# A change to a kernel

A Trainium2 kernel in raw Bass. Each change is traced through the code before it is run; then its result is given, and at the end why.

## The inputs

From the reference program:

~~~python
kernel_name = 'mk_gnn_preln_d1_gnn_r8_98e71b'
_drawn_inputs = setup_inputs
def setup_inputs(seed: int=0):
    np.random.seed(seed)
    _w = jnp.asarray
    def _rec_inputs():
        import jax
        import jax.numpy as jnp
        _gk = jax.random.key(seed)
        x = -0.0005121 + 1.001 * jax.random.normal(jax.random.fold_in(_gk, 1), (12500, 64), jnp.float32)
        _s = jax.random.randint(jax.random.fold_in(_gk, 2), (100000,), 0, 12500, jnp.int32)
        _d = jax.random.randint(jax.random.fold_in(_gk, 3), (100000,), 0, 12500, jnp.int32)
        _loop = jnp.arange(12500, dtype=jnp.int32)
        src = jnp.concatenate([_s, _d, _loop])
        dst = jnp.concatenate([_d, _s, _loop])
        _o = jnp.argsort(dst, stable=True)
        src = src[_o]
        dst = dst[_o]
        edge_weight1 = jax.random.uniform(jax.random.fold_in(_gk, 12), (212500, 1), jnp.float32, 0.0, 0.999999)
        return (x, src, dst, edge_weight1)
    x, src, dst, edge_weight1 = _rec_inputs()
    def _L0_gnn_setup():
        import jax, jax.numpy as jnp
        import numpy as np
        N_NODES = 6250
        N_EDGES = 100000
        NODE_NF = 64
        HIDDEN_NF = 128
        def _linear_params(key, fan_in, fan_out):
            kw, kb = jax.random.split(key)
            bound = 1.0 / np.sqrt(fan_in)
            W = jax.random.uniform(kw, (fan_in, fan_out), minval=-bound, maxval=bound, dtype=jnp.float32)
            b = jax.random.uniform(kb, (fan_out,), minval=-bound, maxval=bound, dtype=jnp.float32)
            return (W, b)
        key = jax.random.key(seed)
        ks = jax.random.split(key, 8)
        h = jax.random.normal(ks[0], (N_NODES, NODE_NF), dtype=jnp.float32)
        row = jax.random.randint(ks[1], (N_EDGES,), 0, N_NODES)
        col = jax.random.randint(ks[2], (N_EDGES,), 0, N_NODES)
        dist = jax.random.uniform(ks[3], (N_EDGES, 1), dtype=jnp.float32)
        eW1, eb1 = _linear_params(ks[4], 2 * NODE_NF + 1, HIDDEN_NF)
        eW2, eb2 = _linear_params(ks[5], HIDDEN_NF, HIDDEN_NF)
        nW1, nb1 = _linear_params(ks[6], HIDDEN_NF + NODE_NF, HIDDEN_NF)
        nW2, nb2 = _linear_params(ks[7], HIDDEN_NF, NODE_NF)
        return {'h': h, 'row': row, 'col': col, 'dist': dist, 'eW1': eW1, 'eb1': eb1, 'eW2': eW2, 'eb2': eb2, 'nW1': nW1, 'nb1': nb1, 'nW2': nW2, 'nb2': nb2}
    _L0_gnn_all = _L0_gnn_setup()
    _L0_gnn_in = {k: v for k, v in _L0_gnn_all.items() if k in ('eW1', 'eb1', 'eW2', 'eb2', 'nW1', 'nb1', 'nW2', 'nb2')}
    del _L0_gnn_all
    return {'x': x, 'src': src, 'dst': dst, 'edge_weight1': edge_weight1, 'L0_gnn_eW1': _L0_gnn_in['eW1'], 'L0_gnn_eb1': _L0_gnn_in['eb1'], 'L0_gnn_eW2': _L0_gnn_in['eW2'], 'L0_gnn_eb2': _L0_gnn_in['eb2'], 'L0_gnn_nW1': _L0_gnn_in['nW1'], 'L0_gnn_nb1': _L0_gnn_in['nb1'], 'L0_gnn_nW2': _L0_gnn_in['nW2'], 'L0_gnn_nb2': _L0_gnn_in['nb2']}
def setup_inputs(seed=0):
    import zlib
    import numpy as np
    out = dict(_drawn_inputs(seed))
    spreads = {}
    factors = {'edge_weight1': 43.543, 'L0_gnn_eb1': 2.706, 'L0_gnn_nb1': 4.602}
    for name, (base, spread) in spreads.items():
        noise = np.random.default_rng([zlib.crc32(name.encode()), seed]).standard_normal(out[name].shape)
        drawn = base * np.exp(spread * noise) if base else spread * noise
        out[name] = jnp.asarray(drawn.astype(out[name].dtype))
    for name, factor in factors.items():
        out[name] = (out[name] * factor).astype(out[name].dtype)
    return out
~~~

## The kernel

This version passes the check below. Parts that the changes do not touch are left out, as marked.

~~~python
import concourse.bass as bass
from concourse import mybir
from contextlib import ExitStack
N, NF, HF = 12500, 64, 128
E = 212500
P = 128
NB = (N + P - 1) // P
NPAD = NB * P
LAST = N - (NB - 1) * P
NBIN = NB + 1
C = 1664
LASTC = E - (P - 1) * C
GC = 4
SC = 32
NS = C // SC
LR = 4
R = 1 << LR
CHB = ((SC * P + NBIN * (R - 1)) // R + NBIN + P - 1) // P
# ... lines 19 to 33 stand in the diff
HC = SC // 2
# ... lines 35 to 38 left out
MARK = 0x4000
# ... lines 40 to 54 stand in the diff
    rows_d = rec_d[0:TRASH, :].rearrange("c (r w) -> (c r) w", w=4)
    q_d = nc.dram_tensor("q_d", (NPAD, HF), fp32).ap()
    hT_d = nc.dram_tensor("hT_d", (NF, NPAD + P), fp32).ap()
    u_d = nc.dram_tensor("u_d", (HF, NPAD), fp32).ap()
    with ExitStack() as ctx:
        def sb(name, shape, dt):
            return ctx.enter_context(nc.sbuf_tensor(name, shape, dt))
        def sem(name):
            return ctx.enter_context(nc.semaphore(name))
        iof = sb("iof", [P, P], fp32)
        iob = sb("iob", [P, P], bf16)
        pidx = sb("pidx", [P, 1], fp32)
        identf = sb("identf", [P, P], fp32)
        identb = sb("identb", [P, P], bf16)
        ones = sb("ones", [P, P], bf16)
# ... lines 70 to 81 stand in the diff
        W1ab = sb("W1ab", [NF, 2, HF], fp32)
        c_bc = sb("c_bc", [P, HF], fp32)
# ... lines 84 to 89 left out
        nb1c = sb("nb1c", [HF, 1], fp32)
# ... lines 91 to 97 left out
        AGG = BIG
# ... lines 99 to 103 left out
        AO = [part(o1 + k * GC * P // 2, GC * P // 2).bitcast(fp16).rearrange("p (c a) -> p c a", a=P) for k in range(4)]
        o1 += 2 * GC * P
        BV = [part(o1 + k * 4 * PW, 4 * PW).bitcast(fp16).rearrange("p (c n) -> p c n", n=PW) for k in range(3)]
# ... lines 107 to 109 left out
        HOT = SC * NBIN
        OHA = part(o1, HOT).bitcast(bf16)
        VTAIL = part(o1 + HOT, NPL * 5 * SC).bitcast(bf16)
        REC = [part(k * CW * 4, CW * 4) for k in range(4)]
# ... lines 114 to 119 stand in the diff
        NH = C // HC
# ... lines 121 to 124 left out
        HD = (NBIN + 15) // 16
# ... lines 126 to 131 left out
        CNT = scratch(HD, NH * 8).bitcast(fp16).rearrange("p (s l) -> p s l", l=16)
# ... lines 133 to 155 left out
        GA = sb("GA", [P, 4 * U * HF], fp32)
        used = [0]
        def ga(shape, dt):
            o, used[0] = used[0], used[0] + shape[1]
            assert used[0] <= 4 * U * HF
            t = GA[:, o:o + shape[1]]
            return t if dt == fp32 else t.bitcast(dt)
# ... lines 163 to 171 left out
        SI = ga([P, NS], fp32)
# ... lines 173 to 178 stand in the diff
        PX = ga([P, 2 * SC], i32)
        MSK = ga([P, NJ], i32)
        BITS = ga([P, CB2], i32)
# ... lines 182 to 220 stand in the diff
            o1 += cols
            assert o1 <= 3584
            return ED[:, o1 - cols:o1]
        SIDE = [ed(R * 4) for k in range(4)]
        XI, SJ, S1, AIX = ed(NS + 1), ed(NS), ed(NS), ed(NS).bitcast(i32)
# ... lines 226 to 232 stand in the diff
        BTt = [ed(2 * P).bitcast(bf16) for k in range(2)]
        assert o1 <= 3072
        SELC = ED[:, CH // 2:CH // 2 + 4 * CW].bitcast(bf16).rearrange("p (c b) -> p c b", b=CW)
        assert CH // 2 + 4 * CW <= CH
        banks = [ctx.enter_context(nc.psum_tensor(f"bk{i}", [P, 512], fp32)) for i in range(8)]
        TRb = banks[4][:, 256:512].bitcast(bf16)
        PZ = [banks[2 + k][:, 0:PW] for k in range(2)]
        DZ = [banks[2 + k][:, PW:PW + 3 * CHB] for k in range(2)]
        XTb = banks[6][:, 256:512].bitcast(bf16)
        TPb = banks[0][:, :].bitcast(bf16)[:, 0:512]
# ... lines 243 to 256 stand in the diff
        NW = 12
        def blocks(g, engine):
# ... lines 259 to 264 stand in the diff
        OFF = 2 * NU + 6
        NSLOT = NR + NU
# ... lines 267 to 270 left out
        when = {x: n for n, x in enumerate(x for x in map(step, range(NSLOT)) if x)}
# ... lines 272 to 283 left out
        def flip_at(t):
            for d in (2, 3):
                if t % 2 == OFF % 2 and bits_at(t - d) is not None:
# ... lines 287 to 293 stand in the diff
                t0 = 24 + 30 * q
# ... lines 295 to 302 left out
        def stage_out(e, q):
            e.wait_ge(s["ht"], 2 * (q + 1))
            e.dma_start(hT_d[:, q * CB * P:(q + 1) * CB * P], HT[q % 2][:, :]).then_inc(s_hq[q % 2], 16)
            if q == NCH - 1:
                e.dma_start(hT_d[:, NPAD:NPAD + P], HT[q % 2][:, 0:P]).then_inc(s_hq[q % 2], 16)
# ... lines 308 to 313 stand in the diff
            w, rows = size(c)
            return t[c * 512:c * 512 + w, :].rearrange("(p j) f -> p (j f)", j=4)
        @block.sync
        def _(e):
# ... lines 318 to 351 left out
            for t in range(32, OFF + 8 * (NS + 2)):
# ... lines 353 to 359 left out
                if (t - OFF - 23) % 8 == 0 and 0 <= q < NS:
                    side(q)
# ... lines 362 to 409 stand in the diff
        def _(e):
            e.memset(SRC[:, LASTC:C], NB * P).then_inc(s["ms"], 1)
            e.memset(DST[:, LASTC:C], 0).then_inc(s["ms"], 1)
            e.memset(TWv[:, LASTC:C], 0.0).then_inc(s["ms"], 1)
# ... lines 414 to 419 left out
            e.memset(onef[:, :], 1.0).then_inc(s["io"], 1)
            e.memset(epsc[:, :], EPS).then_inc(s["ep"], 1)
            iv = INI.rearrange("p (r w) -> p r w", w=4)
            e.memset(INI, 0).then_inc(s["cst"], 1)
            e.wait_ge(s["cst"], 1)
# ... lines 425 to 431 stand in the diff
            e.memset(BITS[:, :], 0).then_inc(s["cst"], 1)
# ... lines 433 to 459 left out
            for v in range(8 * (NS + 2) + 4):
# ... lines 461 to 464 left out
                for q, c in ((v // 8 - 1, v % 8 - 4), (v // 8 - 2, v % 8 + 4)):
                    if 0 <= q < NS and 0 <= c < CHB:
# ... lines 467 to 485 stand in the diff
            def link(ins):
                own[0] += 1
                ins.then_inc(s_v, 1)
                e.wait_ge(s_v, own[0])
# ... lines 490 to 495 left out
            e.tensor_scalar(iw, iw, 13, MARK << 16, ALU.logical_shift_left, ALU.bitwise_or).then_inc(s["ini"], 1)
# ... lines 497 to 594 left out
            def values(n):
# ... lines 596 to 604 left out
                elif n == 3:
                    e.wait_ge(s["ed"], 48)
                    e.tensor_single_scalar(DST, DST, MARK, op=ALU.bitwise_or).then_inc(s["vp"], 1)
                elif n == 4:
                    e.tensor_scalar(T32, TWI, LOW, MARK, ALU.bitwise_and, ALU.bitwise_or).then_inc(s["vp"], 1)
                elif n == 5:
# ... lines 611 to 626 stand in the diff
                link(e.tensor_scalar(dd[:, :], dd[:, :], cl[:, 1:2], None, ALU.mult))
                link(e.scalar_tensor_tensor(out=dl[:, :], in0=SI[:, :], scalar=cl[:, 2:3], in1=dd[:, :],
                                            op0=ALU.mult, op1=ALU.add))
                e.sem_inc(s["df"], 1)
# ... lines 631 to 686 left out
            def indexed(q):
# ... lines 688 to 704 stand in the diff
                X = XC[q % 2]
                nx = sum(16 * (1 + (r == NCH - 1)) for r in range(q % 2, q + 1, 2))
# ... lines 707 to 711 left out
                e.sem_inc(s["xm"], 1)
                if q == NCH - 3:
                    e.memset(X[:, CB - 1, :], 0.0).then_inc(s["ms"], 1)
            def norm2(q, _):
                e.wait_ge(s["rt"], q + 1)
                link(e.reciprocal(st[:, 3, :], st[:, 3, :]))
                e.sem_inc(s["rcp"], 1)
            node = node_steps(((0, 0, norm1), (0, 3, norm2)))
            e.wait_ge(s["zero"], 16 * 16)
            for t in range(NR + OFF + 4):
                v = t - OFF
# ... lines 723 to 729 stand in the diff
                    differences()
                elif 6 <= t <= 18 and t % 2 == 0:
# ... lines 732 to 740 left out
                if v >= 8 and v % 8 == 3:
# ... lines 742 to 749 stand in the diff
            cur = b2_bc
# ... lines 751 to 761 left out
            link(e.memset(AGG[:, 16 * CW:NPAD], 0.0))
# ... lines 763 to 831 stand in the diff
                t = XR[c % 6][0:rows, :]
# ... lines 833 to 852 stand in the diff
            def warm(bank=7):
                e.matmul(banks[bank][:, :], ones[:, :],
                         ones[:, :].rearrange("p (a b) -> p a b", a=1).broadcast_to([P, 4, P]), start=True, stop=True)
            for k in range(20):
                warm()
            ring = (0, 1, 3, 5, 6, 7)
# ... lines 859 to 992 left out
            for t in range(NR + OFF + 4):
# ... lines 994 to 1012 left out
                if 0 <= v < NR:
# ... lines 1014 to 1030 stand in the diff
                e.wait_ge(s["oh"], g + 1)
                ge(e, s["oT"], g)
                for u in range(tiles(g)):
                    last = e.transpose(TPb[:, u * P:(u + 1) * P], OHb[k][:, u, :], identb[:, :])
                last.then_inc(s["tp"], 1)
            def mB(g, k):
                vs = blocks(g, mybir.EngineType.PE)
                e.wait_ge(s["oT"], g + 1)
                e.wait_ge(s["st"], g + 1)
# ... lines 1040 to 1046 stand in the diff
                last.then_inc(s["z1"], 1)
# ... lines 1048 to 1057 left out
            def mD(g, k):
                e.wait_ge(s["e2"], g + 1)
                e.wait_ge(s["of"], g + 1)
                ge(e, s["ad"], (g - 1) * U + 1)
                for u in range(tiles(g)):
                    last = e.matmul(banks[6 + k % 2][:, u * P:(u + 1) * P], E2[k % 2][:, u * HF:(u + 1) * HF],
                                    OHf[k][:, u, :], start=True, stop=True)
# ... lines 1065 to 1071 stand in the diff
                e.matmul(banks[1][:, 0:P], nW1a[:, :], HU, start=True, stop=True).then_inc(s["um"], 1)
# ... lines 1073 to 1093 left out
                e.wait_ge(s["ad"], (FINAL + c) * U + tiles(FINAL + c) + 1)
# ... lines 1095 to 1129 left out
        def _(e):
# ... lines 1131 to 1231 left out
            def tcopy(g, k):
                e.wait_ge(s["tp"], g + 1)
                ge(e, s["z1"], g - 1)
                n = tiles(g) * P
                e.activation(OHT[k % 2][:, 0:n], TPb[:, 0:n], ACT.Copy).then_inc(s["oT"], 1)
                ge(e, s["ap"], g - 3)
                e.activation(OHf[k][:, 0:tiles(g), :], OHb[k][:, 0:tiles(g), :], ACT.Copy).then_inc(s["of"], 1)
            def silu1(g, k):
                e.wait_ge(s["z1"], g + 1)
                ge(e, s["z2"], g - 1)
                n = tiles(g) * P
                e.activation(E1[k % 2][:, 0:n], banks[2][:, 0:n], ACT.Silu, bias=eb1c[:, :]).then_inc(s["e1"], 1)
            def silu2(g, k):
                e.wait_ge(s["z2"], g + 1)
                ge(e, s["ap"], g - 1)
                n = tiles(g) * HF
                e.activation(E2[k % 2][:, 0:n], banks[4][:, 0:n], ACT.Silu).then_inc(s["e2"], 1)
            def load_h(i):
                e.dma_start(HU, hT_d[:, ds(i * P, P)]).then_inc(s["hl"], 16)
            def node_part(i):
                e.wait_ge(s["um"], i + 1)
# ... lines 1253 to 1304 stand in the diff
    import numpy as _np
# ... lines 1306 to 1317 left out
~~~

## The check

Each version is built for the chip and then run in the instruction-level simulator with its race detector on. The run must end, and the outputs must be finite and agree with the reference within bounds. A version can fail by a data race, a semaphore race, a deadlock, NaN or inf, wrong values, a read of memory that it has not written, or a refusal by the build. The simulator fills memory that was never written with NaN and refuses most reads of bytes that still belong to an earlier tile. The race detector takes semaphore waits and drains, with what follows from them, as order. Queue order serves between TensorE's matmuls and transposes, except in the row-tile case below; on another engine it does not order a compute instruction's write after an earlier compute instruction's read, whatever the distance. It also counts as data races, when nothing orders them, two engines on one PSUM bank and 32-partition quadrant, reads included; two matmuls from different row tiles of one tiling mode into one bank and quadrant; and two Pool instructions in which different Q7 cores both read or both write the same 16 partitions, the cores being counted from each operand's start partition. A wait on an engine's compute instruction covers its earlier compute instructions. Most reads of SBUF or PSUM bytes last written under another tensor's name are refused, padding included.

## Change 1, to the kernel above

~~~diff
--- before.py
+++ after.py
@@ -19,15 +19,24 @@
 CH = CHB * P
 CW = CHB * R
 U = 4
-NG = 440
-NT = NG * U
-TRASH = NT * P // R
+CPT = P // R
+NCK = E // R + NB
+NTL = (NCK + CPT - 1) // CPT
+NV = NTL + NB - 1
+NG = (NV + U - 1) // U
+BT16 = 16
+ND16 = (NTL + BT16 - 1) // BT16
+VR = 224
+NVR = (NV + VR - 1) // VR
+NFR = ((NTL + U - 1) // U + VR - 1) // VR
+RING = 256
+GR = 16
+TRASH = ND16 * BT16 * CPT
 SIDE0 = TRASH + NS * CH
-CPT = P // R
-assert E // R + NB * CPT <= NT * CPT
+assert NV == 1770 and NG == 443 and NTL == 1673
 NFC = N // 512
 LASTF = (N - NFC * 512) // 4
-assert NFC * 512 + 4 * LASTF == N and NG % 8 == 0
+assert NFC * 512 + 4 * LASTF == N
 EPS = 1e-5
 POSB = 13
 ND = 24 - POSB
@@ -40,15 +49,18 @@
 LOW = 0x1FFF
 ROWS = [2 * (j % NJ) + j // NJ for j in range(NBT)]
 CB2 = 16
-FINAL = (E // P + 3) // U
-TAIL = (FINAL + 1) // 8 * 8
 NF2 = NFC + 1
-assert (NG - 1) * U < E // P + NB <= NT and FINAL + NFC == NG - 1
+FINAL = NG - 1 - NFC
+TAIL = FINAL // 8 * 8
+def last_visit(b):
+    return (E // R + b) // CPT + b
+assert all(last_visit(min(4 * c + 3, NB - 1)) // U <= FINAL + c for c in range(NF2))
 def ge(eng, sem, val):
     if not isinstance(val, int) or val > 0:
         eng.wait_ge(sem, val)
 def gnn(nc, x, src, dst, ew, eW1, eb1, eW2, eb2, nW1, nb1, nW2, nb2, out):
     fp32, bf16, i32, fp16 = mybir.dt.float32, mybir.dt.bfloat16, mybir.dt.int32, mybir.dt.float16
+    i16 = mybir.dt.int16
     ALU, ACT, AX = mybir.AluOpType, mybir.ActivationFunctionType, mybir.AxisListType
     ds = bass.ds
     rec_d = nc.dram_tensor("rec_d", (SIDE0 + 4 * P, R * 4), fp32).ap()
@@ -70,12 +82,14 @@
         negb = sb("negb", [P, P], bf16)
         onef = sb("onef", [1, 1], fp32)
         Ls = sb("Ls", [P, P], bf16)
-        LATE = sb("LATE", [P, NT], i32)
+        LATE = sb("LATE", [P, 5 * NVR * VR // U], i32)
         BT = LATE[0:1, :]
+        VT = LATE[64:65, :]
+        FREE = LATE[96:97, :]
         LD = LATE[:, 0:ND * P // 2].bitcast(bf16).rearrange("p (k a) -> p k a", a=P)
         BK = LATE[:, ND * P // 2:(ND * P + C) // 2].bitcast(bf16)
         IO4 = LATE[:, (ND * P + C) // 2:(ND * P + C) // 2 + 2 * NBIN].bitcast(bf16).rearrange("p (b r) -> p b r", r=4)
-        assert (ND * P + C) // 2 + 2 * NBIN <= NT
+        assert (ND * P + C) // 2 + 2 * NBIN <= 5 * NVR * VR // U
         Um = sb("Um", [P, P], bf16)
         NMI = sb("NMI", [P, P], bf16)
         onesf = sb("onesf", [P, P], fp32)
@@ -114,6 +128,18 @@
         assert o1 + HOT + NPL * 5 * SC <= NPAD and 16 * CW <= C
         OHS = sb("OHS", [P, 2 * HOT], bf16)
         OH = [t.rearrange("p (u b r) -> p u b r", r=4, b=NBIN) for t in (OHA, OHS[:, :])]
+        MK = OHS[:, 3072:3072 + NVR * VR]
+        assert 3072 + NVR * VR <= 4864 and 4864 + 1024 <= 2 * HOT
+        oo = 0
+        def late(cols):
+            nonlocal oo
+            oo += 2 * cols
+            assert oo <= 3072
+            return OHS[:, oo - 2 * cols:oo].bitcast(fp32)
+        VM = [late(VR) for k in range(2)]
+        V1, V2 = late(VR // 2).bitcast(bf16), late(VR // 2).bitcast(bf16)
+        V3, VI = late(VR), late(VR).bitcast(i32)
+        WR, SH = late(P), late(P)
         TWv = P3all[:, 0:2 * C].bitcast(fp32)
         TWI = P3all[:, 0:2 * C].bitcast(i32)
         BKN, LO = (P3all[:, a * C:(a + 1) * C] for a in (2, 3))
@@ -173,6 +199,9 @@
         IDX = [ga([P, CHB], i32) for k in range(4)]
         cl = ga([P, 8], fp32)
         cli = ga([P, 1], i32)
+        vt = ga([P, 8 + NVR], fp32)
+        vti = ga([P, 2], i32)
+        vtb = ga([P, 1], fp32).bitcast(bf16)
         POS = [ga([P, 2 * SC], fp32) for k in range(2)]
         PI = ga([P, 2 * SC], i32)
         PA = ga([P, 2 * SC], i32)
@@ -182,39 +211,42 @@
         SELR = ga([P, GC * P], fp32).bitcast(bf16).rearrange("p (h k a) -> p h k a", h=2, a=P)
         CB = 7
         NCH = NB // CB
-        XC = [sb(f"XC{j}", [P, CB, NF], fp32) for j in range(2)]
-        XM = sb("XM", [P, CB, NF], fp32)
-        SQ = sb("SQ", [P, CB, NF], fp32)
-        H = [sb(f"H{j}", [P, CB, NF], fp32) for j in range(2)]
+        XN = sb("XN", [P, 6 * CB * NF], fp32)
+        XC0, XC1, XM, SQ, H0, H1 = (XN[:, j * CB * NF:(j + 1) * CB * NF].rearrange("p (b f) -> p b f", f=NF)
+                                    for j in range(6))
+        XC, H = [XC0, XC1], [H0, H1]
         st = sb("st", [P, 4, CB], fp32)
         b2s = XM[:, 0:3, :].rearrange("p a f -> p (a f)").bitcast(bf16).rearrange("p (q f) -> p q f", f=HF)
         b2r = SQ[:, 0:2, :].rearrange("p a f -> p (a f)")
-        HT = [sb(f"HT{j}", [NF, CB * P], fp32) for j in range(2)]
+        HTa = [sb(f"HT{j}", [P, CB * P], fp32) for j in range(2)]
+        HT = [t[0:NF, :] for t in HTa]
         QSall = sb("QS", [P, 2 * CB * HF], fp32)
         QS = [QSall[:, j * CB * HF:(j + 1) * CB * HF].rearrange("p (b f) -> p b f", f=HF) for j in range(2)]
         T32 = QSall[:, 0:C].bitcast(i32)
         BG = 4
         RW = [sb(f"RW{k}", [P, BG * U, 4], fp32) for k in range(2)]
-        LI = [sb(f"LI{k}", [P, BG * U], i32) for k in range(2)]
-        EW = [sb(f"EW{k}", [P, BG * U], i32) for k in range(2)]
-        IX = [sb(f"IX{k}", [P, BG * U], i32) for k in range(2)]
+        IX = HTa[1][:, 0:RING].bitcast(i32)
+        EW = HTa[1][:, RING:2 * RING]
+        LI = HTa[1][:, 2 * RING:2 * RING + RING // 2].bitcast(bf16)
         LOWS = [sb(f"LOWS{k}", [P, BG * U], i32) for k in range(2)]
-        G = [GA[:, k * HF:(k + 1) * HF] for k in range(4 * U)]
+        G = [GA[:, k * HF:(k + 1) * HF] for k in range(GR)]
+        GV = [XN[:, 1536 + k * HF:1536 + (k + 1) * HF] for k in range(2 * U)]
+        assert 1536 + 2 * U * HF <= 6 * CB * NF and GR == 4 * U
         OHb = [OHS[:, k * 512:(k + 1) * 512].rearrange("p (u a) -> p u a", a=P) for k in range(4)]
         OHT = [OHS[:, 2048 + k * 512:2048 + (k + 1) * 512] for k in range(2)]
         ED = sb("ED", [P, 8 * 512], fp32)
         OHf = [ED[:, k * 512:(k + 1) * 512].rearrange("p (u a) -> p u a", a=P) for k in range(4)]
         E1 = [ED[:, (4 + k) * 512:(5 + k) * 512] for k in range(2)]
         E2 = [ED[:, (6 + k) * 512:(7 + k) * 512] for k in range(2)]
-        UR = [OHS[:, 3072 + k * 1024:3072 + (k + 1) * 1024].bitcast(fp32) for k in range(3)] + [sb("UR", [P, 512], fp32)]
+        UR = [OHS[:, 4864:5888].bitcast(fp32), HTa[0][:, P:P + 512], sb("UR", [P, 512], fp32)[:, :]]
         F1 = [QSall[:, HF + k * 512:HF + (k + 1) * 512] for k in range(3)]
         OT = [sb(f"OT{k}", [NF, 512], fp32) for k in range(2)]
-        XR = [t[:, 0:4, :].rearrange("p a f -> p (a f)") for t in (XC[0], XC[1], XM, SQ, H[0], H[1])]
+        XR = [XN[:, k * 256:(k + 1) * 256] for k in range(6)]
         IOJ = ED[:, 0:CH // 2].bitcast(fp16)
-        IR = (NT + 15) // 16
+        IR = ND16 * BT16 // 16
         INI = ED[:, 3072:3072 + IR * 4]
         DCI = ED[:, CH:CH + CHB]
-        IOT = ED[:, 3584:3584 + NG]
+        IOT, IO8 = ED[:, 3584:3584 + VR], ED[:, 3584 + VR:3584 + 2 * VR]
         o1 = CH + CHB
         def ed(cols):
             nonlocal o1
@@ -226,7 +258,6 @@
         ee3 = ed(NS * 3 // 2).bitcast(bf16).rearrange("p (s k) -> p s k", k=3)
         lT = ed(NS)
         MM = ed(CH // 2 + 1).bitcast(bf16)
-        MT = ed(256).bitcast(bf16)
         T16 = [ed(SC * CB2 // 2) for k in range(2)]
         T16b = [t.bitcast(bf16).rearrange("p (c j) -> p c j", j=CB2) for t in T16]
         T16i = [t.bitcast(i32).rearrange("p (c j) -> p c j", j=CB2 // 2) for t in T16]
@@ -243,14 +274,14 @@
         HU = HT[0][:, 0:P]
         US = QS[0][:, 0, :]
         names = ("hl um uc us fa es sp bt pk oq sm cs rr hc cst io w ms ed edc o1 f1 cc lb tl tb df dq m mb o2 p2 tt cm bo vw cb tr tc dc da co vp xs x8 xt sl bv a1 so mm dd dr up rec ai sd0 sd1 sd2 sd3 acc ix "
-                 "xm sq h t1 ht pq p1 r1 r2 p2c p3 rcp ep dk qc fin htd qd ini scat0 scat1 scat2 scat3 "
+                 "xm sq h t1 ht pq p1 r1 r2 p2c p3 rcp ep dk qc fin htd qd ini scat0 scat1 scat2 scat3 va vb arr free "
                  "oh st ad tp z1 z2 ap oT of e1 e2 zero var rt hd fz fu ft fc fo fd outs one").split()
         s = {n: sem("s_" + n) for n in names}
         s_x = [sem(f"s_x{j}") for j in range(2)]
         s_hq = [sem(f"s_hq{j}") for j in range(2)]
         s_rec = [sem(f"s_rec{k}") for k in range(2)]
-        s_g = [sem(f"s_g{k}") for k in range(4 * U)]
-        s_fx = [sem(f"s_fx{k}") for k in range(4)]
+        s_g = [sem(f"s_g{k}") for k in range(GR)]
+        s_fx = [sem(f"s_fx{k}") for k in range(3)]
         s_fy = [sem(f"s_fy{k}") for k in range(6)]
         s_out = [sem(f"s_out{k}") for k in range(6)]
         s_v = sem("s_v")
@@ -259,6 +290,12 @@
             return nc.values_load_multi_w_load_instructions(
                 BT[0:1, ds(g * U, U)], engines=[engine], min_val=0, max_val=(NB - 1) * P,
                 skip_runtime_bounds_check_because="BT is clipped to them when it is made")[1]
+        def visits(g):
+            vs = nc.values_load_multi_w_load_instructions(
+                VT[0:1, 5 * g:5 * g + 5], engines=[mybir.EngineType.DVE], min_val=0, max_val=NTL,
+                skip_runtime_bounds_check_because="they are tile numbers, clipped when they are made")[1]
+            return [nc.s_assert_within(v, 0, RING - 1, skip_runtime_bounds_check_because="a tile's place in the ring")
+                    for v in vs[0:U]] + [vs[U] & 2047]
         block = ctx.enter_context(nc.Block())
         NU = 2 * SC // GC
         NR = NS // 2 * NU
@@ -287,7 +324,7 @@
                     return bits_at(t - d)
             return None
         def tiles(g):
-            return E // P + NB - (NG - 1) * U if isinstance(g, int) and g == NG - 1 else U
+            return NV - (NG - 1) * U if isinstance(g, int) and g == NG - 1 else U
         def node_steps(parts):
             at = {}
             for q in range(NCH):
@@ -308,6 +345,9 @@
             e.wait_ge(s["qc"], CB * (q + 1))
             e.dma_start(q_d[q * CB * P:(q + 1) * CB * P, :].rearrange("(b p) f -> p b f", p=P),
                         QS[q % 2][:, :, :]).then_inc(s_hq[q % 2], 16)
+        def tile_groups():
+            return rows_d.rearrange("(g u p) w -> p g u w", p=P, u=BT16)
+        ONSP = NF2 - 6
         def size(c):
             return (512, P) if c < NFC else (4 * LASTF, LASTF)
         def nodes(t, c):
@@ -362,48 +402,24 @@
             for k in range(4):
                 e.wait_ge(s[f"scat{k}"], 16 * CHB * (NS // 4))
             e.wait_ge(s["acc"], 16 * (NS + 1))
-            rg = rows_d.rearrange("(g u p) w -> p g u w", p=P, u=BG * U)
-            def load_rec(i, k):
-                ge(e, s["ix"], i * 2 + (k - 1))
-                e.dma_start(RW[k][:, :, :], rg[:, ds(i * 2 + k, 1), :, :].rearrange("p a u w -> p (a u) w"))\
+            rg = tile_groups()
+            for k in range(2):
+                e.dma_start(RW[k][:, :, :], rg[:, k:k + 1, :, :].rearrange("p a u w -> p (a u) w"))\
                  .then_inc(s_rec[k], 16)
-            for k in range(2):
-                load_rec(0, k)
-            with e.Fori(1, TAIL // (2 * BG)) as i:
-                for k in range(2):
-                    load_rec(i, k)
-            def load_u(c):
-                ge(e, s["fd"], c - 3)
-                w, rows = size(c)
-                e.dma_start(UR[c % 4][:, 0:w], u_d[:, c * 512:c * 512 + w]).then_inc(s_fx[c % 4], 16)
-            def load_nodes(c):
-                if c >= 6:
-                    e.wait_ge(s_out[c % 6], 16 * (c // 6))
-                w, rows = size(c)
-                e.dma_start(XR[c % 6][0:rows, :], nodes(x, c)).then_inc(s_fy[c % 6], 16)
-            def store(c):
+            e.wait_ge(s["bt"], NVR + NFR)
+            last = (NTL - 1) // 4 - 4
+            for t in range(NTL):
+                e.wait_ge(s_g[t % GR], 16 * (t // GR + 1))
+                e.sem_inc(s["arr"], 1)
+                j = t // 4 - 2
+                if t % 4 == 3 and 0 <= j <= last:
+                    f = e.value_load(FREE[0:1, j:j + 1], min_val=1, max_val=NG)
+                    e.wait_ge(s["st"], f)
+                    e.sem_inc(s["free"], 1)
+            for c in range(ONSP, NF2):
                 e.wait_ge(s["fo"], c + 1)
                 w, rows = size(c)
                 e.dma_start(nodes(out, c), XR[c % 6][0:rows, :]).then_inc(s_out[c % 6], 16)
-            left = list(range(TAIL // BG, NG // BG))
-            for b in left[:2]:
-                load_rec(b // 2, b % 2)
-            e.wait_ge(s["us"], 16 * NB)
-            for c in range(4):
-                load_u(c)
-            for c in range(5):
-                load_nodes(c)
-            for b in left[2:5]:
-                load_rec(b // 2, b % 2)
-            for c in range(NF2):
-                if c + 4 < NF2:
-                    load_u(c + 4)
-                if c == 4:
-                    for b in left[5:]:
-                        load_rec(b // 2, b % 2)
-                store(c)
-                if c + 5 < NF2:
-                    load_nodes(c + 5)
             for k in range(6):
                 e.wait_ge(s_out[k], 16 * ((NF2 - 1 - k) // 6 + 1))
         @block.gpsimd
@@ -425,7 +441,8 @@
             e.iota(iv[:, :, 1:2].bitcast(i32), pattern=[[1, IR], [0, 1]], base=0, channel_multiplier=97,
                    allow_small_or_imprecise_dtypes=True).then_inc(s["io"], 1)
             for t, pat, b0, cm in ((SI[:, :], [[CH, NS]], TRASH, 0), (DCI, [[P, CHB]], 0, 1),
-                                   (SJ, [[0, NS // 4], [P, 4]], SIDE0, 1), (IOT, [[1, NG]], 0, 0), (IOJ, [[1, CH]], 0, 0), (IO4[:, :, :], [[1, NBIN], [0, 4]], 0, 0)):
+                                   (SJ, [[0, NS // 4], [P, 4]], SIDE0, 1), (IOT, [[1, VR]], 0, 0), (IOJ, [[1, CH]], 0, 0), (IO4[:, :, :], [[1, NBIN], [0, 4]], 0, 0),
+                                   (IO8, [[CPT, VR]], 0, 0)):
                 e.iota(t, pattern=pat, base=b0, channel_multiplier=cm,
                        allow_small_or_imprecise_dtypes=True).then_inc(s["io"], 1)
             e.memset(PWR, 0.0).then_inc(s["cst"], 1)
@@ -467,19 +484,15 @@
                         scatter(q, c)
             e.wait_ge(s_hq[0], 32 * (NCH // 2))
             e.wait_ge(s_hq[1], 32 * (NCH // 2) + 16)
-            def gather(g):
-                k = g % 4
-                for u in range(tiles(g)):
-                    if u == 0:
-                        ge(e, s["z1"], g - 3)
-                    if u == 2 and g + 1 < NG and (g + 1) % BG == 0:
-                        e.wait_ge(s["ix"], (g + 1) // BG + 1)
-                    e.indirect_dma_start(G[k % 4 * U + u], None, q_d,
-                                         bass.IndirectOffsetOnAxis(ap=IX[g // BG % 2][:, k * U + u:k * U + u + 1], axis=0))\
-                     .then_inc(s_g[k % 4 * U + u], 16)
             e.wait_ge(s["ix"], 1)
-            for g in range(NG):
-                gather(g)
+            for t in range(NTL):
+                if t % 4 == 0 and t >= GR:
+                    e.wait_ge(s["free"], t // 4 - 3)
+                if t % BT16 == BT16 - 2 and t // BT16 + 1 < ND16:
+                    e.wait_ge(s["ix"], t // BT16 + 2)
+                e.indirect_dma_start(G[t % GR], None, q_d,
+                                     bass.IndirectOffsetOnAxis(ap=IX[:, t % RING:t % RING + 1], axis=0))\
+                 .then_inc(s_g[t % GR], 16)
         @block.vector
         def _(e):
             own = [0]
@@ -611,16 +624,13 @@
                     link(e.tensor_scalar(TWI, TWI, 13, LOW, ALU.logical_shift_right, ALU.bitwise_and))
                 else:
                     e.tensor_single_scalar(TWI, TWI, MARK, op=ALU.bitwise_or).then_inc(s["vp"], 1)
-            def block_tiles():
-                link(e.tensor_scalar(cli[:, :], XI[:, NS:NS + 1], float(CPT), None, ALU.add))
-                link(e.tensor_single_scalar(cli[:, :], cli[:, :], 7 - LR, op=ALU.arith_shift_right))
-                link(e.tensor_scalar(cl[:, 4:5], cli[:, :], cl[:, 1:2], None, ALU.mult))
+            def block_chunks():
+                link(e.scalar_tensor_tensor(out=cl[:, 4:5], in0=XI[:, NS:NS + 1], scalar=1.0, in1=cl[:, 1:2],
+                                            op0=ALU.add, op1=ALU.mult))
                 e.sem_inc(s["tl"], 1)
             def addresses():
                 e.wait_ge(s["tb"], 1)
                 link(e.tensor_copy(cl[:, 5:6], banks[4][:, 0:1]))
-                link(e.tensor_tensor(cl[:, 6:7], cl[:, 5:6], cl[:, 4:5], ALU.add))
-                link(e.tensor_scalar(cl[:, 5:6], cl[:, 5:6], float(CPT), None, ALU.mult))
                 link(e.tensor_scalar(dd[:, :], XI[:, 0:NS], cl[:, 5:6], None, ALU.add))
                 e.tensor_copy(AIX, dd[:, :]).then_inc(s["ai"], 1)
                 link(e.tensor_tensor(dd[:, :], dd[:, :], lbT[:, :], ALU.subtract))
@@ -688,17 +698,54 @@
                 e.wait_ge(s["up"], q + 1)
                 e.scalar_tensor_tensor(out=IDX[q % 4][:, :], in0=dsum[:, :], scalar=1.0, in1=DCI,
                                        op0=ALU.mult, op1=ALU.add).then_inc(s["dr"], 1)
-            def tile_blocks(k, half):
-                if half == 0:
-                    if k:
-                        link(e.tensor_scalar(cl[:, 6:7], cl[:, 6:7], -float(NG), None, ALU.add))
-                    e.tensor_scalar(MT[0:NB, 0:NG], IOT[0:NB, :],
-                                    cl[0:NB, 6:7], None, ALU.is_ge).then_inc(s["m"], 1)
-                else:
-                    e.wait_ge(s["mb"], k + 1)
-                    link(e.tensor_scalar(BT[0:1, k * NG:(k + 1) * NG], banks[0][0:1, 0:NG],
-                                         float(NB - 1), float(HF), ALU.min, ALU.mult))
-                    e.sem_inc(s["bt"], 1)
+            FT, STR, VS, WX, WY, FS = (vt[:, k:k + 1] for k in range(6))
+            RC = vt[:, 8:8 + NVR]
+            def visit_starts():
+                link(e.tensor_copy(vti[:, 0:1], cl[:, 5:6]))
+                link(e.tensor_single_scalar(vti[:, 1:2], vti[:, 0:1], 7 - LR, op=ALU.arith_shift_right))
+                link(e.tensor_copy(FT, vti[:, 1:2]))
+                link(e.scalar_tensor_tensor(out=STR, in0=FT, scalar=float(CPT), in1=cl[:, 5:6],
+                                            op0=ALU.mult, op1=ALU.is_lt))
+                e.tensor_copy(vtb[:, 0:1], STR)
+                link(e.tensor_scalar(SH, iof[:, :], cl[:, 0:1], None, ALU.is_equal))
+                e.sem_inc(s["va"], 1)
+            def visit_weights():
+                e.wait_ge(s["vb"], 1)
+                e.scalar_tensor_tensor(out=VS, in0=banks[0][:, 0:1], scalar=FT, in1=STR, op0=ALU.add, op1=ALU.add)
+                e.scalar_tensor_tensor(out=WX, in0=STR, scalar=float(CPT), in1=banks[0][:, 1:2], op0=ALU.mult, op1=ALU.add)
+                e.scalar_tensor_tensor(out=WY, in0=STR, scalar=float(CPT), in1=cl[:, 4:5], op0=ALU.mult, op1=ALU.add)
+                e.tensor_scalar(FS, FT, -3.0, 0.25, ALU.add, ALU.mult)
+                e.tensor_scalar(RC, IO8[:, 0:NVR], float(VR), cl[:, 3:4], ALU.mult, ALU.add)
+                e.tensor_scalar(WR[:, 0:32], pidx[:, 0:1].broadcast_to([P, 32]), 1.0, float(HF), ALU.is_ge, ALU.mult)
+                link(e.tensor_copy(WR[:, 32:P], STR.broadcast_to([P, 96])))
+                reached_visits(0)
+            def reached_visits(k):
+                first = VS if k < NVR else FS
+                e.tensor_scalar(VM[k % 2][0:NB, :], IOT[0:NB, :], float(VR * (k % NVR)), first[0:NB, :],
+                                ALU.add, ALU.is_ge).then_inc(s["m"], 1)
+            def visit_tables(k):
+                e.wait_ge(s["mb"], k + 1)
+                o = k * VR
+                e.scalar_tensor_tensor(out=V1, in0=IO8, scalar=RC[:, k:k + 1], in1=banks[1][:, 0:VR], op0=ALU.add, op1=ALU.is_ge)
+                link(e.scalar_tensor_tensor(out=V2, in0=IO8, scalar=RC[:, k:k + 1], in1=banks[1][:, VR:2 * VR],
+                                            op0=ALU.add, op1=ALU.is_lt))
+                e.tensor_tensor(MK[:, o:o + VR], V1, V2, ALU.mult)
+                e.tensor_copy(BT[0:1, o:o + VR], banks[0][0:1, 0:VR])
+                link(e.scalar_tensor_tensor(out=V3[64:65, :], in0=banks[0][64:65, 0:VR], scalar=-1.0,
+                                            in1=IOT[64:65, :], op0=ALU.mult, op1=ALU.add))
+                link(e.tensor_scalar(VI[64:65, :], V3[64:65, :], float(o), float(NTL - 1), ALU.add, ALU.min))
+                to = VT[0:1, 5 * (o // U):5 * ((o + VR) // U)].rearrange("p (g k) -> p g k", k=U + 1)
+                of = VI[64:65, :].rearrange("p (g k) -> p g k", k=U)
+                e.tensor_single_scalar(to[:, :, 0:U], of, RING - 1, op=ALU.bitwise_and)
+                link(e.tensor_scalar(to[:, :, U:U + 1], of[:, :, U - 1:U], 1.0, None, ALU.add))
+                e.sem_inc(s["bt"], 1)
+            def free_tables(k):
+                e.wait_ge(s["mb"], NVR + k + 1)
+                link(e.scalar_tensor_tensor(out=V3[96:97, :], in0=IOT[96:97, :], scalar=float(U),
+                                            in1=banks[0][96:97, 0:VR], op0=ALU.mult, op1=ALU.add))
+                link(e.tensor_scalar(VI[96:97, :], V3[96:97, :], float(U * VR * k + 7), None, ALU.add))
+                link(e.tensor_single_scalar(FREE[0:1, k * VR:(k + 1) * VR], VI[96:97, :], 2, op=ALU.arith_shift_right))
+                e.sem_inc(s["bt"], 1)
             def bc(t):
                 return t.rearrange("p (b f) -> p b f", f=1).broadcast_to([P, CB, NF])
             def norm1(q, _):
@@ -723,7 +770,7 @@
                 if t < NSLOT and step(t):
                     ranks(*step(t))
                 if t == 0:
-                    block_tiles()
+                    block_chunks()
                 elif t == 2:
                     addresses()
                 elif t == 4:
@@ -742,8 +789,19 @@
                     indexed(v // 8 - 1)
                 if 0 <= v < NR and v % 8 == 1:
                     reached(v // 8)
-                if NSLOT < t <= NSLOT + 12 and (t - NSLOT - 1) % 3 < 2:
-                    tile_blocks((t - NSLOT - 1) // 3, (t - NSLOT - 1) % 3)
+                if t == NSLOT + 1:
+                    e.wait_ge(s["io"], 13)
+                    visit_starts()
+                elif t == NSLOT + 3:
+                    visit_weights()
+                elif t >= NSLOT + 5 and (t - NSLOT - 5) % 2 == 0 and (t - NSLOT - 5) // 2 < NVR + NFR:
+                    k = (t - NSLOT - 5) // 2
+                    if k + 1 < NVR + NFR:
+                        reached_visits(k + 1)
+                    if k < NVR:
+                        visit_tables(k)
+                    else:
+                        free_tables(k - NVR)
                 for f, q, b in node.get(t, ()):
                     f(q, b)
             e.wait_ge(s["w"], 16 * 11)
@@ -763,69 +821,55 @@
             for k in range(4):
                 e.wait_ge(s[f"scat{k}"], 16 * CHB * (NS // 4))
             e.memset(AGG[:, 0:16 * CW], 0.0).then_inc(s["ad"], 1)
-            def decode(j, k, n, used=None):
+            def decode(j):
+                k, o = j % 2, j % GR * BT16
                 raw = RW[k].bitcast(i32)
-                e.wait_ge(s_rec[k], n * 16 + 16)
-                if used is not None:
-                    e.wait_ge(s["oh"], used)
-                    e.wait_ge(s["st"], used)
+                half = RW[k].rearrange("p u w -> p (u w)").bitcast(i16).rearrange("p (u w) -> p u w", w=8)
+                e.wait_ge(s_rec[k], 16 * (j // 2 + 1))
                 e.tensor_scalar(LOWS[k][:, :], raw[:, :, 2], 13, LOW, ALU.logical_shift_right, ALU.bitwise_and)\
                  .then_inc(s["dk"], 1)
-                e.tensor_scalar(LI[k][:, :], raw[:, :, 0], 19, 19, ALU.logical_shift_right, ALU.logical_shift_left)
+                e.tensor_single_scalar(LI[:, o:o + BT16].bitcast(i16), half[:, :, 1], 0x7FF8, op=ALU.bitwise_and)
                 e.wait_ge(s["dk"], j * 2 + 1)
                 e.scalar_tensor_tensor(out=LOWS[k][:, :], in0=raw[:, :, 3], scalar=LOW << 13, in1=LOWS[k][:, :],
                                        op0=ALU.bitwise_and, op1=ALU.bitwise_or).then_inc(s["dk"], 1)
-                e.tensor_scalar(IX[k][:, :], raw[:, :, 1], 13, MARK - 1, ALU.logical_shift_right, ALU.bitwise_and)
+                e.tensor_scalar(IX[:, o:o + BT16], raw[:, :, 1], 13, MARK - 1, ALU.logical_shift_right, ALU.bitwise_and)
                 e.wait_ge(s["dk"], j * 2 + 2)
-                e.scalar_tensor_tensor(out=EW[k][:, :], in0=raw[:, :, 0], scalar=13, in1=LOWS[k][:, :],
+                e.scalar_tensor_tensor(out=EW[:, o:o + BT16].bitcast(i32), in0=raw[:, :, 0], scalar=13, in1=LOWS[k][:, :],
                                        op0=ALU.logical_shift_left, op1=ALU.bitwise_or).then_inc(s["ix"], 1)
-            def build(g, k, j=None):
-                if j is not None:
-                    e.wait_ge(s["ix"], j + 1)
+            def build(g, lo):
+                if g % BG == 0:
+                    e.wait_ge(s["ix"], min(ND16, g // BG + 1))
                 ge(e, s["tp"], g - 3)
                 ge(e, s["of"], g - 3)
-                li = LI[k // BG][:, :].bitcast(fp32)
                 for u in range(tiles(g)):
-                    w = k % BG * U + u
-                    ins = e.tensor_scalar(OHb[k % 4][:, u, :], iob[:, :], li[:, w:w + 1], None, ALU.is_equal)
+                    v = g * U + u
+                    ins = e.tensor_scalar(OHb[g % 4][:, u, :], iob[:, :], LI[:, ds(lo[u], 1)], MK[:, v:v + 1],
+                                          ALU.is_equal, ALU.mult)
                 ins.then_inc(s["oh"], 1)
-            def weigh(i, k):
-                ew = EW[k // BG][:, :].bitcast(fp32)
-                for u in range(tiles(i * 8 + k)):
-                    w = k % BG * U + u
-                    e.wait_ge(s_g[k % 4 * U + u], i * 32 + (k // 4 * 16 + 16))
-                    ins = e.scalar_tensor_tensor(out=G[k % 4 * U + u], in0=c_bc[:, :], scalar=ew[:, w:w + 1],
-                                                 in1=G[k % 4 * U + u], op0=ALU.mult, op1=ALU.add)
+            def weigh(g, lo):
+                ge(e, s["z1"], g - 1)
+                e.wait_ge(s["arr"], lo[U])
+                for u in range(tiles(g)):
+                    ins = e.scalar_tensor_tensor(out=GV[g % 2 * U + u], in0=c_bc[:, :], scalar=EW[:, ds(lo[u], 1)],
+                                                 in1=GA[:, ds(lo[u] % GR * HF, HF)], op0=ALU.mult, op1=ALU.add)
                 ins.then_inc(s["st"], 1)
-            def add(g, k):
+            def add(g, at):
                 e.wait_ge(s["ap"], g + 1)
-                vs = blocks(g, mybir.EngineType.DVE)
-                for u, v in enumerate(vs[0:tiles(g)]):
+                for u in range(tiles(g)):
                     e.wait_ge(s["ad"], g * U + (u + 1))
-                    e.tensor_tensor(AGG[:, ds(v, P)], banks[6 + k % 2][:, u * P:(u + 1) * P],
-                                    AGG[:, ds(v, P)], ALU.add).then_inc(s["ad"], 1)
-            decode(0, 0, 0)
-            decode(1, 1, 0)
-            build(0, 0, 0)
-            for k in range(8):
-                build(k + 1, (k + 1) % 8, (k + 1) // BG if (k + 1) % BG == 0 else None)
-                weigh(0, k)
-                if k >= 2:
-                    add(k - 2, k % 4)
-                if k % BG == BG - 1:
-                    decode(2 + k // BG, k // BG, 1, k + 1)
-            with e.Fori(1, TAIL // 8) as i:
-                for k in range(8):
-                    build(i * 8 + (k + 1), (k + 1) % 8, i * 2 + (k + 1) // BG if (k + 1) % BG == 0 else None)
-                    weigh(i, k)
-                    add(i * 8 + (k - 2), k % 4)
-                    if k % BG == BG - 1:
-                        decode(i * 2 + (2 + k // BG), k // BG, i + 1, i * 8 + (k + 1))
+                    e.tensor_tensor(AGG[:, ds(at[u], P)], banks[6 + g % 2][:, u * P:(u + 1) * P],
+                                    AGG[:, ds(at[u], P)], ALU.add).then_inc(s["ad"], 1)
+            e.wait_ge(s["t1"], NCH)
+            e.wait_ge(s_hq[1], 32 * (NCH // 2) + 16)
+            decode(0)
+            decode(1)
+            now = visits(0)
+            build(0, now)
             def hidden(c):
                 w, rows = size(c)
                 e.wait_ge(s["fz"], c + 1)
-                e.wait_ge(s_fx[c % 4], 16 * (c // 4 + 1))
-                u = UR[c % 4][:, 0:w]
+                e.wait_ge(s_fx[c % 3], 16 * (c // 3 + 1))
+                u = UR[c % 3][:, 0:w]
                 e.tensor_tensor(u, banks[1][:, 0:w], u, ALU.add).then_inc(s["fa"], 1)
             def finish(c):
                 w, rows = size(c)
@@ -833,20 +877,22 @@
                 e.wait_ge(s_fy[c % 6], 16 * (c // 6 + 1))
                 e.wait_ge(s["ft"], c + 1)
                 e.tensor_tensor(t, banks[5][0:rows, 0:4 * NF], t, ALU.add).then_inc(s["fo"], 1)
-            for g in range(TAIL, FINAL + NF2 + 6):
+            for g in range(FINAL + NF2 + 6):
                 c = g - FINAL
                 if 0 <= c - 4 < NF2:
                     hidden(c - 4)
+                then = visits(g + 1) if g + 1 < NG else None
                 if g + 1 < NG:
-                    build(g + 1, (g + 1) % 8, (g + 1) // BG if (g + 1) % BG == 0 else None)
+                    build(g + 1, then)
                 if g < NG:
-                    weigh(g // 8, g % 8)
-                if g - 2 < NG:
-                    add(g - 2, (g - 2) % 4)
-                if g % BG == BG - 1 and g // BG + 2 < NG // BG:
-                    decode(g // BG + 2, g // BG % 2, g // (2 * BG) + 1, g + 1)
+                    weigh(g, now)
+                if 0 <= g - 2 < NG:
+                    add(g - 2, blocks(g - 2, mybir.EngineType.DVE))
+                if g % BG == BG - 1 and g // BG + 2 < ND16:
+                    decode(g // BG + 2)
                 if 0 <= c - 6 < NF2:
                     finish(c - 6)
+                now = then
         @block.tensor
         def _(e):
             e.wait_ge(s["io"], 5)
@@ -1014,17 +1060,26 @@
                     matchrow(v)
                 if t == NSLOT:
                     e.wait_ge(s["tt"], len(when))
-                if v - 2 < NR and t >= NSLOT:
+                if v - 2 < NR and NSLOT <= t < NSLOT + 4:
                     warm(1)
                     warm(1)
                 if 0 <= v - 2 < NR and (v - 2) % 8 == 7:
                     chunks((v - 2) // 8)
-                if NSLOT < t <= NSLOT + 12 and (t - NSLOT - 1) % 3 == 0:
-                    k = (t - NSLOT - 1) // 3
+                if t == NSLOT + 2:
+                    e.wait_ge(s["va"], 1)
+                    e.matmul(banks[0][:, 0:1], Ls[0:NB, :], vtb[0:NB, 0:1], start=True, stop=True)
+                    e.matmul(banks[0][:, 1:2], SH[0:NB, :], cl[0:NB, 4:5], start=True, stop=True).then_inc(s["vb"], 1)
+                elif t >= NSLOT + 4 and (t - NSLOT - 4) % 2 == 0 and (t - NSLOT - 4) // 2 < NVR + NFR:
+                    k = (t - NSLOT - 4) // 2
                     e.wait_ge(s["m"], k + 1)
-                    e.matmul(banks[0][0:1, 0:NG], ones[0:NB, 0:1],
-                             MT[0:NB, 0:NG],
-                             start=True, stop=True).then_inc(s["mb"], 1)
+                    ge(e, s["bt"], k)
+                    for j in range(4):
+                        warm(0)
+                    m = VM[k % 2][0:NB, :]
+                    if k < NVR:
+                        for j, w in enumerate((vt[0:NB, 3:4], vt[0:NB, 4:5])):
+                            e.matmul(banks[1][:, j * VR:(j + 1) * VR], w.broadcast_to([NB, P]), m, start=True, stop=True)
+                    e.matmul(banks[0][:, 0:VR], WR[0:NB, :], m, start=True, stop=True).then_inc(s["mb"], 1)
                 for f, q, b in node.get(t, ()):
                     f(q, b)
             def mA(g, k):
@@ -1040,7 +1095,7 @@
                 ge(e, s["e1"], g)
                 for u, v in enumerate(vs[0:tiles(g)]):
                     z = banks[2][:, u * P:(u + 1) * P]
-                    e.matmul(z, G[k * U + u], identf[:, :], is_transpose=True, start=True, stop=False)
+                    e.matmul(z, GV[k % 2 * U + u], identf[:, :], is_transpose=True, start=True, stop=False)
                     for q in range(3):
                         last = e.matmul(z, P3[q][:, ds(v, HF)], OHT[k % 2][:, u * P:(u + 1) * P],
                                         start=False, stop=(q == 2))
@@ -1065,7 +1120,7 @@
                 last.then_inc(s["ap"], 1)
             e.wait_ge(s["p3"], NB)
             e.wait_ge(s["qc"], NB)
-            e.wait_ge(s["bt"], 4)
+            e.wait_ge(s["bt"], NVR + NFR)
             def node_part(i):
                 e.wait_ge(s["hl"], i * 16 + 16)
                 ge(e, s["uc"], i)
@@ -1253,52 +1308,66 @@
                 ge(e, s["us"], i * 16)
                 e.activation(US, banks[1][:, 0:P], ACT.Copy).then_inc(s["uc"], 1)
                 e.wait_ge(s["uc"], i + 1)
-                e.dma_start(u_d[:, ds(i * P, P)], US).then_inc(s["us"], 16)
+                e.dma_start(u_d[:, i * P:(i + 1) * P], US).then_inc(s["us"], 16)
                 load_h(i + 1)
+            rg = tile_groups()
+            def load_rec(j):
+                e.wait_ge(s["ix"], j - 1)
+                e.dma_start(RW[j % 2][:, :, :], rg[:, j:j + 1, :, :].rearrange("p a u w -> p (a u) w"))\
+                 .then_inc(s_rec[j % 2], 16)
+            def load_u(c):
+                ge(e, s["fd"], c - 2)
+                w, rows = size(c)
+                e.dma_start(UR[c % 3][:, 0:w], u_d[:, c * 512:c * 512 + w]).then_inc(s_fx[c % 3], 16)
+            def load_nodes(c):
+                if c >= 6:
+                    e.wait_ge(s_out[c % 6], 16 * (c // 6))
+                w, rows = size(c)
+                e.dma_start(XR[c % 6][0:rows, :], nodes(x, c)).then_inc(s_fy[c % 6], 16)
+            def store(c):
+                e.wait_ge(s["fo"], c + 1)
+                w, rows = size(c)
+                e.dma_start(nodes(out, c), XR[c % 6][0:rows, :]).then_inc(s_out[c % 6], 16)
             e.wait_ge(s["w"], 16 * 11)
             e.wait_ge(s_hq[0], 32 * (NCH // 2))
             e.wait_ge(s_hq[1], 32 * (NCH // 2) + 16)
             load_h(0)
-            for k in range(4):
-                tcopy(k, k)
-                if k:
-                    silu2(k - 1, k - 1)
-                silu1(k, k)
-                if k == 0:
-                    node_part(0)
-            for lo, hi in ((1, NB), (NB, TAIL // 4)):
-                with e.Fori(lo, hi) as i:
-                    for k in range(4):
-                        g = i * 4 + k
-                        tcopy(g, k)
-                        silu2(i * 4 + (k - 1), (k - 1) % 4)
-                        silu1(g, k)
-                        if k == 0 and hi == NB:
-                            node_part(i)
-            e.wait_ge(s["hl"], 16 * (NB + 1))
-            e.wait_ge(s["us"], 16 * NB)
+            load_rec(2)
             def silu3(c):
                 w, rows = size(c)
                 e.wait_ge(s["fa"], c + 1)
                 ge(e, s["fu"], c - 2)
-                e.activation(F1[c % 3][:, 0:w], UR[c % 4][:, 0:w], ACT.Silu, bias=nb1c[:, :]).then_inc(s["fd"], 1)
+                e.activation(F1[c % 3][:, 0:w], UR[c % 3][:, 0:w], ACT.Silu, bias=nb1c[:, :]).then_inc(s["fd"], 1)
             def columns(c):
                 w, rows = size(c)
                 e.wait_ge(s["fu"], c + 1)
                 ge(e, s["ft"], c - 1)
                 e.activation(OT[c % 2][:, 0:w], banks[3][0:NF, 0:w], ACT.Identity, bias=nb2c[:, :]).then_inc(s["fc"], 1)
-            for g in range(TAIL, FINAL + NF2 + 5):
+            for g in range(FINAL + NF2 + 7):
                 c = g - FINAL
                 if g < NG:
                     tcopy(g, g % 4)
-                if g - 1 < NG:
+                if 0 <= g - 1 < NG:
                     silu2(g - 1, (g - 1) % 4)
                 if g < NG:
                     silu1(g, g % 4)
+                if g % 4 == 0 and g // 4 < NB:
+                    node_part(g // 4)
+                if g % 4 == 1 and g // 4 + 3 < ND16:
+                    load_rec(g // 4 + 3)
+                if c == 0:
+                    e.wait_ge(s["hl"], 16 * (NB + 1))
+                    e.wait_ge(s["us"], 16 * NB)
+                if 0 <= c - 2 < NF2:
+                    load_u(c - 2)
+                if 0 <= c - 3 < NF2:
+                    load_nodes(c - 3)
                 if 0 <= c - 4 < NF2:
                     silu3(c - 4)
                 if 0 <= c - 5 < NF2:
                     columns(c - 5)
+                if 0 <= c - 7 < ONSP:
+                    store(c - 7)
 _INS = ["x", "src", "dst", "edge_weight1", "L0_gnn_eW1", "L0_gnn_eb1", "L0_gnn_eW2", "L0_gnn_eb2",
         "L0_gnn_nW1", "L0_gnn_nb1", "L0_gnn_nW2", "L0_gnn_nb2"]
 def kernel(**inputs):
~~~

### Trace

1. The hunks, in the diff's order:
- Constants: tile, visit and ring sizes replace `NG = 440`; `TRASH`, `FINAL` and `TAIL` are recomputed.
- SBUF: `LATE` grows and gains `VT` (partition 64) and `FREE` (96). `MK`, `VM`, `V1..V3`, `VI`, `WR`, `SH` go into `OHS`. `vt`, `vti`, `vtb` go into `GA`. `XN` joins the six node buffers. `IX`, `EW`, `LI` become rings in `HTa[1]`. `GV` lies in `XN`, and `UR` has 3 slots.
- Semaphores `va vb arr free` are added; `s_fx` has 3.
- SP: record loads reduce to two, then an `arr`/`free` loop and the last stores.
- Pool: `IO8` iota; one gather per tile.
- DVE: visit tables, masked `build`, `weigh` into `GV`, unrolled loop.
- PE: table matmuls in banks 0 and 1; `mB` reads `GV`.
- ACT: unrolled loop with loads and stores.

2. Constants. E//R = 13281, NB = 98, NCK = 13379, NTL = 1673, NV = 1770, NG = 443, all as asserted. ND16 = 105, giving 1680 tiles. NVR = 8 (1792 visits) and NFR = 2 (448 entries). `LATE` has 2240 columns; VT needs 5*448 = 2240. NF2 = 25, FINAL = 418, TAIL = 416. For c = 24, last_visit(97) = 1672+97 = 1769, group 442 = FINAL+24. The asserts hold.

3. `OHS` layout in bf16 columns. VM takes 896, V1 and V2 448, V3 and VI 896, WR and SH 512: 2752, below 3072. MK ends at 4864, and UR[0] at 5888 of 6336. Could `SH` overwrite `OH[1]` while it is read? `visit_starts` has four linked operations before it, which cover DVE. PE's use of OH is in omitted lines; rank steps end before NSLOT. No overlap is shown.

4. Table arithmetic. A block takes `XI+1` chunks, total at most 13379. FT = start>>3, and STR marks a start inside a tile. VS = exclusive prefix of STR + FT + STR, which is the block's first visit. The sums of WX and WY over reached blocks are 8*#STR + start and + end, so `V1*V2` selects the block's chunks, given cl[:,0] = p+1 and cl[:,3] = p//16 from omitted lines. BT is 128 times the block number, at most 12416. VT's tile is v-#STR, clipped to 1672. Surplus visits have chunk numbers past the last end, so their mask is zero. Per-block counts near 136 stay exact even in bf16.

5. Ordering of the tables. DVE increments `va` at NSLOT+1. PE writes bank 0 at NSLOT+2; DVE waits `vb`. PE trip k waits `m >= k+1` and `bt >= k`. DVE emits `m` k+2 before waiting `mb >= k+1`. Trip 0: m=1 precedes. Trip 9: PE at NSLOT+22, DVE at NSLOT+23, inside the 458-trip range (last is NSLOT+25). `VM[(k+1)%2]` is overwritten after `mb >= k`, and banks 0 and 1 after `bt >= k`. Each DVE instruction has one PSUM input, within the Trainium skill's PSUM page. The two `start=True` matmuls into bank 0 columns 0 and 1 clear bits, not data.

6. `io >= 13`: seven list iotas, the `iv` iota and `onef` make 9 visible. If four come earlier, which fits PE's wait of 5 with `onef`, the total is 13. The omitted lines decide; the count is consistent.

7. Gather ring. Can two gathers on one `s_g` be outstanding? Tile t in block B waits `free >= B-3`, so SP has done j = B-4, after passing tile 4(B-2)+3. The gather 16 earlier had then been waited for. SP frees j = 0..414, 415 increments; B = 418 needs 415. `FREE[j] = (4j+7+#STR)>>2` is last visit group + 1 for tile 4j+3; at j=414 at most 440.

8. Deadlock? The group finishing tile 4j+3 reaches at most tile 4j+6, and SP has passed 4j+11. Gather 16m+14 waits `ix >= m+2`, from `decode(m+1)` at DVE group 4m-1, which needs at most 16m arrivals. ACT at g=4n+1 loads record n+3 after ix n+2, produced at DVE group 4n-1. DVE needs it at 4n+7. No cycle.

9. Ring reuse. Visits lag by at most 97 tiles. `decode` after group g writes up to tile 4g+47 and so replaces tile 4g-209 at most. DVE's queue alone does not order that write after old reads of LI and EW; `add` waits `ap >= g-1`, whose chain includes `oh` and `st` of those groups. Pool's IX reads are covered by `arr`. RW is reloaded after the ix two back, and LOWS is covered by build's ix wait.

10. `GV`: `weigh(g)` waits `z1 >= g-1`, so PE has read g-2. First use overlays SQ, H0 and H1; `t1 >= NCH` is the printed wait, and the hT stores from HTa[1] close by `s_hq[1]`. PE's other HT reads are in omitted lines, and the residual planes and QS stores depend on them. GA overwritten by gather 0 follows `ix >= 1`, after all table work.

11. Values. `half[:,:,1] & 0x7FF8` is the top 13 bits less the sign. The planes carry MARK 0x4000 plus a field below it, so the sign is unused as far as printed. A pad of 0 matches no marked value. LI and MK pointer scalars are both bf16, and the Trainium skill's page on DVE scalar operands allows that when they share a dtype. Masked rows produce finite messages and zero aggregation. Pad indices reach 97*127+104 = 12423, inside q_d.

12. Epilogue. ACT issues `load_u(c')` at c'+2 with `fd >= c'-2`; silu3 up to c'-3 was issued one trip earlier. `load_nodes(c')` at c'+3 waits for store c'-6, issued at c'+1. ACT stores 0..18, SP 19..24. Store 19 shares `s_out[1]` with 1, 7 and 13, but load 19 waited for 48. `UR[1]` at columns 128..639 misses `HU`. `tiles(442)` = 2 and `ad` ends consistently.

13. SBUF grows by roughly 1.5 KiB per partition net; semaphores by 3. No total can be formed. Dynamic slices: `lo%16*128+128` is at most 2048, and LI and EW indices stay below 256.

14. Weighing. No fault is established. The riskiest access is the ring gather into GA against lagging reads, closed by `e.wait_ge(s["free"], t // 4 - 3)` fed by `e.wait_ge(s["st"], f)`. Residual risk lies in the omitted lines for OHS, HT and H readers and in build acceptance of the register-indexed bf16 scalars. The forecast is a pass.

Verdict before the run: it passes the check (chance of passing: 73 in 100).

### Result

The version passed the check. It also gave the right result on a Trainium2 chip.

## Why change 1 passed

A near version failed with a data race:

~~~text
PsumBankConflict: PSUM bank conflict (core 0): DVE READ(bk0) and the earlier PE WRITE(bk0) both use PSUM bank 0, partitions 0-31, and nothing orders them: the earlier instruction is PE instruction #4764 and engine DVE is only synchronized with PE instructions through #4753.
Prior Instruction I-88857 :  PE Matmult out=[dt.float32@bk0_set+256:[[512, 128], [1, 256]]] in=[dt.bfloat16@ones_set:[[128, 128], [0, 2], [1, 128]], dt.bfloat16@ones_set:[[128, 128], [1, 128]]] start_tensor_calc=True stop_tensor_calc=True tile_size=(128, 128) tile_position=(0, 0) 
[cut]
~~~

From that version to this one (the hunks that bear on the fault; 5 others are left out):

~~~diff
--- before.py
+++ after.py
@@ -1061,8 +1061,7 @@
                 if t == NSLOT:
                     e.wait_ge(s["tt"], len(when))
-                if v - 2 < NR and t >= NSLOT:
-                    for k in range(4):
-                        e.matmul(banks[0][:, 256:512], ones[:, :],
-                                 ones[:, :].rearrange("p (a b) -> p a b", a=1).broadcast_to([P, 2, P]), start=True, stop=True)
+                if v - 2 < NR and NSLOT <= t < NSLOT + 4:
+                    warm(1)
+                    warm(1)
                 if 0 <= v - 2 < NR and (v - 2) % 8 == 7:
                     chunks((v - 2) // 8)
@@ -1075,4 +1074,6 @@
                     e.wait_ge(s["m"], k + 1)
                     ge(e, s["bt"], k)
+                    for j in range(4):
+                        warm(0)
                     m = VM[k % 2][0:NB, :]
                     if k < NVR:
~~~

PSUM bank 0 is the easiest place to break. PE writes it for each table trip while DVE reads it in `visit_tables` and `free_tables`.

In the near version, PE issued four warming matmuls into `banks[0][:, 256:512]` on every trip with `v - 2 < NR and t >= NSLOT`, with no wait on DVE. The message names that write, `bk0_set+256` with 256 columns from `ones`, against a DVE read of bk0: DVE was synchronized only through #4753, the write is #4764. Disjoint columns do not help, because the PSUM page and the checker's rule go by bank and quadrant.

Here `warm(1)` writes bank 1, not bank 0, and runs only for `NSLOT <= t < NSLOT + 4`, before the matmuls of table trip 0. `warm(0)` stands behind `e.wait_ge(s["m"], k + 1)` and `ge(e, s["bt"], k)`, so DVE's reads of trip k-1 are finished. For k = 0, `m` comes after the linked `visit_weights`, which did the earlier bank 0 reads. The matmul that increments `mb` follows the warming ones, and DVE waits on `mb` before it reads bank 0 or 1. The five other hunks are not printed here, and the message names nothing beyond the bank 0 write and read.

The trace in hindsight. The forecast was right. Step 5 decided it: its `m`, `bt`, `mb` chain is what closes the bank risk. It never mentions the `warm(0)` and `warm(1)` matmuls, though they are where the near version failed. Step 9 is false in "writes up to tile 4g+47" and "replaces tile 4g-209 at most": for g = 4n+3, `decode(g // BG + 2)` ends at tile 16n+47 = 4g+35 and replaces up to 4g-221. The lag of at most 97 tiles still leaves room. Steps 3, 4, 6, 10 and 11 rest partly on omitted lines. The pass settles the `io` count of 13, the build's acceptance of the register-indexed bf16 scalars, and the doubts over OHS, HT and H readers in the simulator; the chip run separately gave right values.

To carry over. When filler matmuls are added or moved beside table work, check for each that a wait orders it after the other engine's last read of that PSUM bank, and that a later semaphore covers it before the next read, even if its columns are disjoint.
